# A change to a kernel

A Trainium2 kernel in Tile for eight cores. Each change is traced through the code before it is run; then its result is given, and at the end why.

## The inputs

From the reference program:

~~~python
kernel_name = 'mk_adj_resnorm_d4_adj_r2_09accc'
~~~

The reference program's inputs, by name, type and shape, before any split over the cores:

~~~text
x: bfloat16 [16, 512, 128]
adj: bfloat16 [512, 512]
L0_gnn_node_vec1: bfloat16 [512, 10]
L0_gnn_node_vec2: bfloat16 [10, 512]
L0_gnn_W: bfloat16 [896, 128]
L0_gnn_b: bfloat16 [128]
L1_gnn_W1: bfloat16 [256, 128]
L1_gnn_b1: bfloat16 [256]
L1_gnn_g1: bfloat16 [256]
L1_gnn_be1: bfloat16 [256]
L1_gnn_W2: bfloat16 [128, 256]
L1_gnn_b2: bfloat16 [128]
L1_gnn_g2: bfloat16 [128]
L1_gnn_be2: bfloat16 [128]
L2_gnn_Wg0: bfloat16 [128, 128]
L2_gnn_bg0: bfloat16 [128]
L2_gnn_Wg1: bfloat16 [128, 128]
L2_gnn_bg1: bfloat16 [128]
L2_gnn_Wih: bfloat16 [4, 512, 128]
L2_gnn_Whh: bfloat16 [4, 512, 128]
L2_gnn_bih: bfloat16 [4, 512]
L2_gnn_bhh: bfloat16 [4, 512]
L3_gnn_alpha_train: bfloat16 [512]
L3_gnn_w: bfloat16 [128, 128]
L3_gnn_d: bfloat16 [128]
L3_gnn_fc_in_w: bfloat16 [128, 128]
L3_gnn_fc_in_b: bfloat16 [128]
~~~

## The kernel

This version passes the check below.

~~~python
import math
from contextlib import ExitStack
from concourse import mybir
BF = mybir.dt.bfloat16
F32 = mybir.dt.float32
I32 = mybir.dt.int32
ALU = mybir.AluOpType
ACTF = mybir.ActivationFunctionType
AX = mybir.AxisListType
def input_shard_spec():
    return {"x": (("core_a", "core_b", "hbm"), None, None)}
def kernel(tc, ins, outs):
    nc = tc.nc
    out = outs[0]
    GROUPS = [list(range(8))]
    DT = 1.0 / 8.0
    EPS = 1e-5
    S128 = math.sqrt(128.0)
    V, A, P, TE = nc.vector, nc.scalar, nc.gpsimd, nc.tensor
    mm = nc.tensor.matmul
    GATE = [2, 0, 1, 3]
    with ExitStack() as es:
        sb = es.enter_context(tc.sbuf_pool(name="sb", bufs=1))
        wk = es.enter_context(tc.sbuf_pool(name="wk", bufs=2))
        pp = es.enter_context(tc.psum_pool(name="pp", bufs=1))
        es.enter_context(tc.manual_schedule())
        cnt = [0]
        def T(shape, dt, name):
            return sb.tile(shape, dt, name=name)
        def PS(bank, shape=(128, 512), dt=F32):
            cnt[0] += 1
            return pp.tile(list(shape), dt, name="ps%d" % cnt[0], offset=2048 * bank)
        A_sb = T([128, 4, 512], BF, "A_sb")
        xr = T([128, 2, 4, 128], BF, "xr")
        nv1 = T([128, 4, 10], BF, "nv1")
        nv2 = T([10, 512], BF, "nv2")
        W0 = T([128, 7, 128], BF, "W0")
        W1n = T([128, 2, 128], BF, "W1n")
        W2n = T([128, 256], BF, "W2n")
        Wg0 = T([128, 128], BF, "Wg0")
        Wg1 = T([128, 128], BF, "Wg1")
        Wihn = T([128, 4, 4, 128], BF, "Wihn")
        Whhn = T([128, 3, 4, 128], BF, "Whhn")
        w3 = T([128, 128], BF, "w3")
        fc = T([128, 128], BF, "fc")
        alp = T([128, 4], BF, "alp")
        b8 = T([128, 4, 128], BF, "b8")
        cols = T([128, 12], BF, "cols")
        adjv = ins["adj"].rearrange("(p t) m -> p t m", t=4)
        nc.sync.dma_start(out=nv1[:], in_=ins["L0_gnn_node_vec1"].rearrange("(p t) k -> p t k", t=4))
        nc.scalar.dma_start(out=nv2[:], in_=ins["L0_gnn_node_vec2"][:, :])
        nc.sync.dma_start(out=A_sb[:, 0:2, :], in_=adjv[:, 0:2, :])
        nc.scalar.dma_start(out=A_sb[:, 2:4, :], in_=adjv[:, 2:4, :])
        nc.sync.dma_start(out=xr[:], in_=ins["x"].rearrange("b (p t) d -> p b t d", t=4))
        nc.scalar.dma_start(out=W0[:], in_=ins["L0_gnn_W"].rearrange("(k d) o -> d k o", d=128))
        A.preload_act_table_set("natural_log_exp_and_others")
        idn = T([128, 128], BF, "idn")
        ones = T([128, 128], BF, "ones")
        nones = T([128, 1], BF, "nones")
        E4 = T([128, 4, 512], BF, "E4")
        onesw = T([128, 512], BF, "onesw")
        V.memset(idn[:], 0.0)
        V.memset(onesw[:], 1.0)
        V.memset(ones[:], 1.0)
        V.memset(E4[:], 0.0)
        V.memset(nones[:], -1.0)
        V.memset(b8[:], 0.0)
        P.affine_select(out=idn[:], in_=idn[:], compare_op=ALU.not_equal, fill=1.0, base=0,
                        pattern=[[-1, 128]], channel_multiplier=1)
        Cm = T([128, 128], BF, "Cm")
        P.tensor_scalar(Cm[:], idn[:], -1.0 / 128.0, None, ALU.add)
        P.affine_select(out=E4[:], in_=E4[:], compare_op=ALU.not_equal, fill=1.0, base=0,
                        pattern=[[1, 4], [-1, 512]], channel_multiplier=4)
        def col(name, j, n=1):
            nc.sync.dma_start(out=cols[:, j:j + n], in_=ins[name][:].rearrange("(c p) -> p c", p=128))
        col("L0_gnn_b", 0)
        nc.sync.dma_start(out=W1n[:], in_=ins["L1_gnn_W1"].rearrange("(c p) d -> p c d", p=128))
        nc.sync.dma_start(out=W2n[:], in_=ins["L1_gnn_W2"][:, :])
        nc.sync.dma_start(out=w3[:], in_=ins["L3_gnn_w"][:, :])
        col("L3_gnn_d", 9)
        nc.sync.dma_start(out=fc[:], in_=ins["L3_gnn_fc_in_w"][:, :])
        col("L1_gnn_g1", 1, 2)
        col("L1_gnn_be1", 3, 2)
        nc.sync.dma_start(out=Wihn[:], in_=ins["L2_gnn_Wih"].rearrange("q (g m) h -> m q g h", g=4))
        col("L3_gnn_fc_in_b", 10)
        col("L1_gnn_g2", 5)
        col("L1_gnn_be2", 6)
        nc.sync.dma_start(out=alp[:], in_=ins["L3_gnn_alpha_train"].rearrange("(p t) -> p t", t=4))
        nc.sync.dma_start(out=Wg0[:], in_=ins["L2_gnn_Wg0"][:, :])
        nc.sync.dma_start(out=Wg1[:], in_=ins["L2_gnn_Wg1"][:, :])
        col("L2_gnn_bg0", 7)
        col("L2_gnn_bg1", 8)
        nc.sync.dma_start(out=b8[0:4], in_=ins["L2_gnn_bih"].rearrange("q (g m) -> g q m", g=4))
        nc.sync.dma_start(out=b8[4:8], in_=ins["L2_gnn_bhh"].rearrange("q (g m) -> g q m", g=4))
        nc.sync.dma_start(out=Whhn[:], in_=ins["L2_gnn_Whh"][1:4].rearrange("q (g m) h -> m q g h", g=4))
        b0c, g1c, be1c, g2c, be2c = cols[:, 0:1], cols[:, 1:3], cols[:, 3:5], cols[:, 5:6], cols[:, 6:7]
        bg0c, bg1c, d3c, fcbc = cols[:, 7:8], cols[:, 8:9], cols[:, 9:10], cols[:, 10:11]
        def bc(ap, n=128):
            return ap.to_broadcast([128, n])
        def rep4(ap, k=4):
            return ap.unsqueeze(1).to_broadcast([ap.shape[0], k, 128])
        def rb(ap):
            return ap.unsqueeze(2).to_broadcast([128, ap.shape[1], 128])
        WihT = T([128, 4, 4, 128], BF, "WihT")
        WhhT = T([128, 3, 4, 128], BF, "WhhT")
        idf = T([128, 128], F32, "idf")
        wTf = T([128, 2, 128], F32, "wTf")
        dcl = T([128, 1], F32, "dcl")
        idc = T([128, 128], F32, "idc")
        M1 = T([128, 128], F32, "M1")
        M2 = T([128, 128], F32, "M2")
        M4 = T([128, 128], F32, "M4")
        Q = T([128, 9, 128], F32, "Q")
        fcf = T([128, 128], F32, "fcf")
        fcbf = T([128, 1], F32, "fcbf")
        ImM = T([128, 128], F32, "ImM")
        S = T([128, 8, 128], F32, "S")
        Fb = T([128, 9, 128], F32, "Fb")
        G = T([128, 9, 128], BF, "G")
        bin9 = T([128, 9], F32, "bin9")
        bef = T([128, 9, 128], F32, "bef")
        bet = T([128, 9, 128], BF, "bet")
        ind = T([128, 4, 256], BF, "ind")
        icol = T([128, 4], BF, "icol")
        Dg0 = T([128, 128], BF, "Dg0")
        ale = T([128, 4], F32, "ale")
        alcb = T([128, 4], BF, "alcb")
        PT = T([128, 4, 512], BF, "PT")
        tmpP = T([128, 4, 512], BF, "tmpP")
        CB = [float(math.comb(8, a)) for a in range(9)]
        def f_tr(W, D, q, bank, eng):
            p = PS(bank, (128, 4, 128), BF)
            for s in range(4):
                TE.transpose(p[:, s, :], W[:, q, GATE[s], :], idn[:])
            eng(out=D[:, q], in_=p[:])
        def f_c0():
            P.tensor_copy(out=idf[:], in_=idn[:])
            P.tensor_scalar(idc[:], idf[:], 1.0 - DT, None, ALU.mult)
            P.tensor_scalar(Q[:, 0, :], idf[:], -1.0 / 128.0, None, ALU.add)
            P.tensor_scalar(S[:, 7, :], Q[:, 0, :], DT, None, ALU.mult)
            for a in range(9):
                P.memset(bin9[:, a:a + 1], CB[a])
        def f_m2():
            p = PS(2, (128, 128))
            mm(p[:], lhsT=wTf[:, 1, :], rhs=wTf[:, 0, :], start=True, stop=True)
            V.scalar_tensor_tensor(out=M1[:], in0=p[:], scalar=DT, in1=idc[:], op0=ALU.mult, op1=ALU.add)
        def f_a():
            p = PS(3, (128, 2, 128))
            mm(p[:, 0, :], lhsT=M1[:], rhs=Q[:, 0, :], start=True, stop=True, skip_group_check=True)
            mm(p[:, 1, :], lhsT=M1[:], rhs=M1[:], start=True, stop=True, skip_group_check=True)
            A.copy(out=Q[:, 1, :], in_=p[:, 0, :])
            A.copy(out=M2[:], in_=p[:, 1, :])
        def f_b():
            p = PS(0, (128, 3, 128))
            mm(p[:, 0:2, :], lhsT=M2[:], rhs=Q[:, 0:2, :], start=True, stop=True, skip_group_check=True)
            mm(p[:, 2, :], lhsT=M2[:], rhs=M2[:], start=True, stop=True, skip_group_check=True)
            A.copy(out=Q[:, 2:4, :], in_=p[:, 0:2, :])
            A.copy(out=M4[:], in_=p[:, 2, :])
        def f_c():
            p = PS(1, (128, 4, 128))
            mm(p[:], lhsT=M4[:], rhs=Q[:, 0:4, :], start=True, stop=True)
            return lambda: A.copy(out=Q[:, 4:8, :], in_=p[:])
        def f_d():
            p = PS(6, (128, 128))
            mm(p[:], lhsT=M4[:], rhs=Q[:, 4, :], start=True, stop=True)
            V.tensor_copy(out=Q[:, 8, :], in_=p[:])
        def f_S(a, bank):
            p = PS(bank, (128, 128))
            mm(p[:], lhsT=ImM[:], rhs=S[:, a, :], start=True, stop=True)
            V.scalar_tensor_tensor(out=S[:, a - 1, :], in0=Q[:, 8 - a, :], scalar=DT * CB[a], in1=p[:],
                                   op0=ALU.mult, op1=ALU.add)
            if a == 1:
                P.tensor_add(out=S[:, 0, :], in0=S[:, 0, :], in1=Q[:, 0, :])
        def f_F(i, bank):
            p = PS(bank, (128, 3, 128))
            mm(p[:], lhsT=fcf[:], rhs=Q[:, 3 * i:3 * i + 3, :], start=True, stop=True)
            return lambda eng: eng(out=Fb[:, 3 * i:3 * i + 3, :], in_=p[:])
        def f_G(a):
            if a == 8:
                P.tensor_copy(out=G[:, 8, :], in_=Fb[:, 0, :])
            else:
                P.tensor_scalar(Fb[:, 8 - a, :], Fb[:, 8 - a, :], CB[a], None, ALU.mult)
                P.tensor_add(out=G[:, a, :], in0=Fb[:, 8 - a, :], in1=S[:, a, :])
        betc = T([128, 9], BF, "betc")
        def f_B0(bank):
            p = PS(bank, (128, 9))
            for k in range(9):
                mm(p[:, k:k + 1], lhsT=Q[:, k, :], rhs=fcbf[:], start=True, stop=True, skip_group_check=True)
            V.tensor_mul(out=betc[:], in0=p[:], in1=bin9[:])
        def f_B(i, bank, eng):
            p = PS(bank, (128, 3, 128))
            for j in range(3):
                mm(p[:, j, :], lhsT=bc(betc[:, 3 * i + j:3 * i + j + 1]), rhs=idn[:], start=True, stop=True,
                   skip_group_check=True)
            eng(out=bet[:, 3 * i:3 * i + 3, :], in_=p[:])
        def f_al():
            V.tensor_scalar(ale[:], ale[:], 1.0, None, ALU.add)
            V.reciprocal(ale[:], ale[:])
            V.tensor_scalar(alcb[:], ale[:], 0.5 * DT, None, ALU.mult)
        def f_ind():
            P.tensor_add(out=icol[:], in0=idn[:, 0:4], in1=idn[:, 4:8])
            for s in range(4):
                P.tensor_copy(out=ind[:, s, :], in_=bc(icol[:, GATE[s]:GATE[s] + 1], 256))
            P.tensor_mul(out=Dg0[:], in0=idn[:], in1=bc(bg0c))
        def f_PT(u):
            P.tensor_sub(out=tmpP[:, u, :], in0=AT[:, u, :], in1=E4[:, u, :])
            P.tensor_mul(out=PT[:, u, :], in0=tmpP[:, u, :], in1=al_bc[:])
        def warm(bank, n, w=512):
            p = PS(bank)
            for _ in range(n):
                mm(p[:, 0:w], lhsT=onesw[:, 0:128], rhs=onesw[:, 0:w], start=True, stop=True)
        f_c0()
        warm(7, 5, 384)
        nv1T = T([10, 4, 128], BF, "nv1T")
        p = PS(0, (128, 4, 128), BF)
        for t in range(4):
            TE.transpose(p[0:10, t, :], nv1[:, t, :], idn[:])
        V.tensor_copy(out=nv1T[:], in_=p[0:10])
        warm(7, 3, 256)
        mx = T([128, 4], F32, "mx")
        nmx = T([128, 4], F32, "nmx")
        ssum = T([128, 4], F32, "ssum")
        zs = []
        for t in range(4):
            p = PS(1 + t)
            mm(p[:], lhsT=nv1T[:, t, :], rhs=nv2[:], start=True, stop=True)
            z = T([128, 512], F32, "z%d" % t)
            V.tensor_scalar(z[:], p[:], 0.0, 0.0, ALU.max, ALU.max, accum_out=mx[:, t:t + 1])
            V.tensor_scalar(nmx[:, t:t + 1], mx[:, t:t + 1], -1.0, None, ALU.mult)
            zs.append(z)
        def expo(t):
            e = wk.tile([128, 512], BF, name="e")
            A.activation(e[:], zs[t][:], ACTF.Exp, bias=nmx[:, t:t + 1], accum_out=ssum[:, t:t + 1])
        AT = T([128, 4, 512], BF, "AT")
        pA = [PS(b, (128, 4, 128), BF) for b in (5, 6, 7, 0)]
        for t in range(4):
            for u in range(4):
                TE.transpose(pA[u][:, t, :], A_sb[:, t, u::4], idn[:])
        def evA(eng, u):
            eng(out=AT[:, u, :].rearrange("q (p t) -> q t p", t=4), in_=pA[u][:])
        expo(0)
        expo(1)
        evA(A.copy, 0)
        expo(2)
        evA(A.copy, 1)
        expo(3)
        evA(V.tensor_copy, 2)
        evA(V.tensor_copy, 3)
        xT = T([128, 2, 512], BF, "xT")
        p = PS(1, (128, 2, 4, 128), BF)
        for b in range(2):
            for t in range(4):
                TE.transpose(p[:, b, t, :], xr[:, b, t, :], idn[:])
        A.copy(out=xT[:, 0, :].rearrange("q (p t) -> q t p", t=4), in_=p[:, 0])
        pxT = p
        def bcast(cl, name, bank, eng):
            p = PS(bank)
            for t in range(4):
                mm(p[:], lhsT=bc(cl[:, t:t + 1]), rhs=E4[:, t, :], start=(t == 0), stop=(t == 3))
            r = T([128, 512], BF, name)
            eng(out=r[:], in_=p[:])
            return r
        wt = T([128, 5, 128], F32, "wt")
        P.tensor_add(out=wt[:, 0, :], in0=W0[:, 0, :], in1=idn[:])
        P.tensor_add(out=wt[:, 1:3, :], in0=W0[:, 1:3, :], in1=W0[:, 3:5, :])
        P.tensor_copy(out=wt[:, 3:5, :], in_=W0[:, 5:7, :])
        dj = T([128, 4, 128], BF, "dj")
        for t in range(4):
            P.tensor_mul(out=dj[:, t, :], in0=A_sb[:, t, t::4], in1=idn[:])
        P.tensor_scalar(dcl[:], d3c, 0.0, 1.0, ALU.max, ALU.min)
        wm = T([128, 5], F32, "wm")
        V.tensor_reduce(out=wm[:], in_=wt[:], op=ALU.add, axis=AX.X)
        V.tensor_scalar(wm[:], wm[:], -1.0 / 128.0, None, ALU.mult)
        Wc = T([128, 5, 128], BF, "Wc")
        P.tensor_tensor(out=Wc[:], in0=wt[:], in1=rb(wm[:]), op=ALU.add)
        AE = T([128, 4, 512], BF, "AE")
        for u in range(3):
            P.tensor_add(out=AE[:, u, :], in0=AT[:, u, :], in1=E4[:, u, :])
        rs = T([128, 4], F32, "rs")
        V.reciprocal(rs[:], ssum[:])
        a4 = T([128, 4], BF, "a4")
        V.tensor_mul(out=a4[:], in0=ssum[:], in1=rs[:])
        V.tensor_copy(out=xT[:, 1, :].rearrange("q (p t) -> q t p", t=4), in_=pxT[:, 1])
        s_bc = T([128, 512], BF, "s_bc")
        p = PS(2)
        for u in range(4):
            mm(p[:], lhsT=ones[:], rhs=AT[:, u, :], start=(u == 0), stop=(u == 3))
        A.copy(out=s_bc[:], in_=p[:])
        pd = PS(4, (128, 4))
        for t in range(4):
            for u in range(4):
                mm(pd[:, t:t + 1], lhsT=AT[:, u, t::4], rhs=ones[:, 0:1], start=(u == 0), stop=False)
            for u in range(4):
                mm(pd[:, t:t + 1], lhsT=A_sb[:, u, t::4], rhs=ones[:, 0:1], start=False, stop=False)
            mm(pd[:, t:t + 1], lhsT=dj[:, t, :], rhs=nones[:], start=False, stop=True)
        a_bc = bcast(a4, "a_bc", 3, A.copy)
        p_m1 = PS(1, (128, 128), BF)
        TE.transpose(p_m1[:], w3[:], idn[:])
        lnd = T([128, 4], F32, "lnd")
        dinv = T([128, 4], F32, "dinv")
        dinvb = T([128, 4], BF, "dinvb")
        A.activation(lnd[:], pd[:], ACTF.Ln, bias=1.0)
        A.activation(dinvb[:], lnd[:], ACTF.Exp, scale=-0.5)
        A.activation(dinv[:], lnd[:], ACTF.Exp, scale=-0.5)
        A.copy(out=wTf[:, 0, :], in_=p_m1[:])
        A.mul(wTf[:, 1, :], p_m1[:], dcl[:, 0:1])
        scl = T([128, 4, 2, 512], BF, "scl")
        for b in range(2):
            V.tensor_mul(out=scl[:, 0, b], in0=xT[:, b], in1=s_bc[:])
            V.tensor_mul(out=scl[:, 1, b], in0=scl[:, 0, b], in1=s_bc[:])
        for b in range(2):
            V.tensor_mul(out=scl[:, 2, b], in0=xT[:, b], in1=a_bc[:])
            V.tensor_mul(out=scl[:, 3, b], in0=scl[:, 2, b], in1=a_bc[:])
            if b == 0:
                V.tensor_add(out=AE[:, 3, :], in0=AT[:, 3, :], in1=E4[:, 3, :])
        x1 = T([128, 2, 4, 128], BF, "x1")
        x1d = T([128, 2, 4, 128], BF, "x1d")
        pl0 = [PS(5, (128, 4, 128)), PS(6, (128, 4, 128))]
        for b in range(2):
            mm(pl0[b][:], lhsT=bc(b0c), rhs=rep4(Cm[:]), start=True, stop=False, skip_group_check=True)
        def l0mm(b, ks):
            for k in ks:
                for t in range(4):
                    src = xT[:, b, t::4] if k == 0 else scl[:, k - 1, b, t::4]
                    mm(pl0[b][:, t, :], lhsT=src, rhs=Wc[:, k, :], start=False, stop=(t == 3 and k == 4),
                       skip_group_check=True)
        l0mm(0, (0,))
        l0mm(1, (0,))
        di_bc = bcast(dinvb, "di_bc", 7, A.copy)
        l0mm(0, (1, 2, 3, 4))
        l0mm(1, (1, 2, 3, 4))
        AH = T([128, 4, 512], BF, "AH")
        for u in (2, 3):
            P.tensor_mul(out=AH[:, u, :], in0=AE[:, u, :], in1=di_bc[:])
        V.tensor_mul(out=AH[:, 0:2, :], in0=AE[:, 0:2, :], in1=di_bc[:].unsqueeze(1).to_broadcast([128, 2, 512]))
        f_m2()
        P.tensor_sub(out=ImM[:], in0=idf[:], in1=M1[:])
        P.tensor_copy(out=fcf[:], in_=fc[:])
        P.tensor_copy(out=fcbf[:], in_=fcbc)
        f_ind()
        W12T = T([128, 4, 128], BF, "W12T")
        p = PS(0, (128, 4, 128), BF)
        for j, s in enumerate([W1n[:, 0, :], W1n[:, 1, :], W2n[:, 0:128], W2n[:, 128:256]]):
            TE.transpose(p[:, j, :], s, idn[:])
        pW12 = p
        def sumsq(p, n, eng, name):
            if eng is A:
                ss = T([128, n], F32, "ss" + name)
                for t in range(n):
                    j2 = wk.tile([128, 128], BF, name="j2a")
                    A.activation(j2[:], p[:, t, :], ACTF.Square, accum_out=ss[:, t:t + 1])
                return ss[:], 1.0 / 128.0
            st = T([128, n, 6], F32, "st" + name)
            mv = T([128, n, 2], F32, "mv" + name)
            for t in range(n):
                V.bn_stats(out=st[:, t, :], in_=p[:, t, :])
            for t in range(n):
                V.bn_aggr(out=mv[:, t, :], in_=st[:, t, :])
            return mv[:, :, 1], 1.0
        def rstd_act(r, ss, scale, n, name):
            l = wk.tile([128, n], F32, name="ln" + name)
            A.activation(l[:], ss, ACTF.Ln, scale=scale, bias=EPS)
            A.activation(r, l[:], ACTF.Exp, scale=-0.5)
        r0 = [T([128, 4], F32, "rl0_%d" % b) for b in range(2)]
        rd0 = [T([128, 4], F32, "rdl0_%d" % b) for b in range(2)]
        ss = [sumsq(pl0[0], 4, A, "l0"), sumsq(pl0[1], 4, V, "l0")]
        for b in range(2):
            rstd_act(r0[b][:], *ss[b], 4, "l0%d" % b)
            V.tensor_mul(out=rd0[b][:], in0=r0[b][:], in1=dinv[:])
            V.tensor_tensor(out=x1d[:, b], in0=pl0[b][:], in1=rb(rd0[b][:]), op=ALU.mult)
        A.copy(out=W12T[:], in_=pW12[:])
        f_a()
        warm(1, 4)
        snd1 = T([128, 2, 3], F32, "snd1")
        snd2 = T([128, 1, 3], F32, "snd2")
        P.memset(snd1[:], 1.0)
        P.memset(snd2[:], 1.0)
        agT = T([128, 2, 512], BF, "agT")
        pag = [PS(7), PS(0)]
        h1p = {}
        st1 = T([128, 2, 2, 6], F32, "st1")
        def agg1(b, us):
            for u in us:
                mm(pag[b][:], lhsT=x1d[:, b, u, :], rhs=AH[:, u, :], start=(u == 0), stop=(u == 3))
        def w1mm(b):
            for c in range(2):
                p = PS(3 + 2 * b + c)
                mm(p[:], lhsT=W12T[:, c, :], rhs=agT[:, b, :], start=True, stop=True)
                V.bn_stats(out=st1[:, c, b, :], in_=p[:])
                h1p[b, c] = p
        for b in range(2):
            V.tensor_tensor(out=x1[:, b], in0=pl0[b][:], in1=rb(r0[b][:]), op=ALU.mult)
        agg1(0, range(4))
        A.copy(out=agT[:, 0, :], in_=pag[0][:])
        agg1(1, range(3))
        w1mm(0)
        agg1(1, (3,))
        A.copy(out=agT[:, 1, :], in_=pag[1][:])
        A.activation(ale[:], alp[:], ACTF.Exp, scale=-1.0)
        w1mm(1)
        for c in range(2):
            V.bn_aggr(out=snd1[:, c, 1:3], in_=st1[:, c, :, :])
        def send(snd, n, name):
            rcv = T([128, 8, n, 3], F32, name)
            with tc.collective(replica_groups=GROUPS, shared_outs=[rcv[:]], sems=1) as cc:
                inc = cc.remote_dma_broadcast_einops(rcv[:].rearrange("p r c k -> p r (c k)"),
                                                     snd[:].rearrange("p c k -> p (c k)"),
                                                     remote_sem=cc.sems[0], repeat="R p f -> S p R f")
                cc.wait_inc(cc.sems[0], inc, acquire=[rcv[:]])
            return rcv
        def bn_scale(rcv, n, gam, bet, name):
            mv = T([128, n, 2], F32, name + "mv")
            for c in range(n):
                V.bn_aggr(out=mv[:, c, :], in_=rcv[:, :, c, :])
            rstd = T([128, n], F32, name + "r")
            l = T([128, n], F32, name + "l")
            A.activation(l[:], mv[:, :, 1], ACTF.Ln, bias=EPS)
            A.activation(rstd[:], l[:], ACTF.Exp, scale=-0.5)
            sc = T([128, n], F32, name + "sc")
            nsc = T([128, n], F32, name + "nsc")
            sh = T([128, n], F32, name + "sh")
            V.scalar_tensor_tensor(out=nsc[:], in0=rstd[:], scalar=-1.0, in1=gam, op0=ALU.mult, op1=ALU.mult)
            V.tensor_mul(out=sc[:], in0=rstd[:], in1=gam)
            for c in range(n):
                V.scalar_tensor_tensor(out=sh[:, c:c + 1], in0=mv[:, c, 0:1], scalar=nsc[:, c:c + 1],
                                       in1=bet[:, c:c + 1], op0=ALU.mult, op1=ALU.add)
            return sc, sh
        rcv1 = send(snd1, 2, "rcv1")
        f_tr(Wihn, WihT, 0, 1, A.copy)
        f_tr(Wihn, WihT, 1, 2, A.copy)
        f_b()
        f_tr(Wihn, WihT, 2, 7, V.tensor_copy)
        warm(1, 2)
        f_al()
        sc1, sh1 = bn_scale(rcv1, 2, g1c, be1c, "e1")
        oT = T([128, 2, 512], BF, "oT")
        st2 = T([128, 2, 6], F32, "st2")
        hh = T([128, 2, 2, 512], BF, "hh")
        hl = T([128, 2, 512], BF, "hl")
        fc_ev = f_c()
        po = [PS(7), PS(0)]
        for b in range(2):
            A.activation(hh[:, b, 0, :], h1p[b, 0][:], ACTF.Relu, bias=sh1[:, 0:1], scale=sc1[:, 0:1])
            V.tensor_scalar(hl[:, b, :], h1p[b, 1][:], sc1[:, 1:2], sh1[:, 1:2], ALU.mult, ALU.add)
            V.tensor_scalar(hh[:, b, 1, :], hl[:, b, :], 0.0, None, ALU.max)
            for c in range(2):
                mm(po[b][:], lhsT=W12T[:, 2 + c, :], rhs=hh[:, b, c, :], start=(c == 0), stop=(c == 1))
        fc_ev()
        for b in range(2):
            V.bn_stats(out=st2[:, b, :], in_=po[b][:])
            A.copy(out=oT[:, b, :], in_=po[b][:])
        V.bn_aggr(out=snd2[:, 0, 1:3], in_=st2[:])
        rcv2 = send(snd2, 1, "rcv2")
        px2 = [PS(3, (128, 4, 128)), PS(4, (128, 4, 128))]
        for b in range(2):
            mm(px2[b][:], lhsT=idn[:], rhs=x1[:, b], start=True, stop=False, skip_group_check=True)
        f_tr(Whhn, WhhT, 0, 5, V.tensor_copy)
        f_d()
        ev0 = f_F(0, 1)
        ev1 = f_F(1, 2)
        warm(5, 2)
        sc2, sh2 = bn_scale(rcv2, 1, g2c, be2c, "e2")
        ev0(A.copy)
        ev1(A.copy)
        SC = T([128, 128], BF, "SC")
        DC = T([128, 128], BF, "DC")
        V.tensor_scalar(SC[:], Cm[:], sc2[:, 0:1], None, ALU.mult)
        V.tensor_scalar(DC[:], Cm[:], sh2[:, 0:1], None, ALU.mult)
        x2 = T([128, 2, 4, 128], BF, "x2")
        for b in range(2):
            for t in range(4):
                mm(px2[b][:, t, :], lhsT=oT[:, b, t::4], rhs=SC[:], start=False, stop=False, skip_group_check=True)
            mm(px2[b][:], lhsT=ones[:], rhs=rep4(DC[:]), start=False, stop=True, skip_group_check=True)
        rx = [T([128, 4], F32, "rx2_%d" % b) for b in range(2)]
        al_bc = bcast(alcb, "al_bc", 0, V.tensor_copy)
        ev2 = f_F(2, 1)
        warm(2, 1)
        ssx = [sumsq(px2[0], 4, A, "x2"), sumsq(px2[1], 4, V, "x2")]
        for b in range(2):
            rstd_act(rx[b][:], *ssx[b], 4, "x2%d" % b)
            V.tensor_tensor(out=x2[:, b], in0=px2[b][:], in1=rb(rx[b][:]), op=ALU.mult)
        ev2(A.copy)
        hT = T([128, 2, 512], BF, "hT")
        ag = T([128, 2, 512], BF, "ag")
        h1 = T([128, 2, 512], BF, "h1")
        gr = T([128, 2, 4, 128], BF, "gr")
        pa = [PS(7), PS(2)]
        for b in range(2):
            for u in range(4):
                mm(pa[b][:], lhsT=x2[:, b, u, :], rhs=AT[:, u, :], start=(u == 0), stop=(u == 3))
            (A.copy if b == 0 else V.tensor_copy)(out=ag[:, b, :], in_=pa[b][:])
        pb = [PS(5), PS(6)]
        for b in range(2):
            mm(pb[b][:], lhsT=Dg0[:], rhs=s_bc[:], start=True, stop=False)
            mm(pb[b][:], lhsT=Wg0[:], rhs=ag[:, b, :], start=False, stop=True)
            A.activation(h1[:, b, :], pb[b][:], ACTF.Relu)
        pc = [PS(3, (128, 4, 128)), PS(4, (128, 4, 128))]
        for b in range(2):
            mm(pc[b][:], lhsT=bc(bg1c), rhs=rep4(idn[:]), start=True, stop=False, skip_group_check=True)
            for t in range(4):
                mm(pc[b][:, t, :], lhsT=h1[:, b, t::4], rhs=Wg1[:], start=False, stop=(t == 3), skip_group_check=True)
            (A.copy if b == 0 else V.tensor_copy)(out=gr[:, b], in_=pc[b][:])
        A.preload_act_table_set("sigmoid_and_others")
        pe = [PS(0), PS(1)]
        for b in range(2):
            for u in range(4):
                mm(pe[b][:], lhsT=gr[:, b, u, :], rhs=AT[:, u, :], start=(u == 0), stop=(u == 3))
            if b == 0:
                A.activation(hT[:, b, :], pe[b][:], ACTF.Relu)
            else:
                V.tensor_scalar(hT[:, b, :], pe[b][:], 0.0, None, ALU.max)
        HB = T([128, 2, 512], BF, "HB")
        units = []
        for b in range(2):
            us = []
            for half in range(2):
                sl = slice(256 * half, 256 * half + 256)
                us.append(dict(q=0, k=0, n=256, x=hT[:, b, sl], dst=HB[:, b, sl], last=True))
            for q, n, e in ((1, 256, 512), (2, 170, 510), (3, 128, 512)):
                for k in range(q + 1):
                    us.append(dict(q=q, k=k, n=n, x=HB[:, b, k:e:q + 1], dst=HB[:, b, q:e:q + 1], last=(k == q)))
            units.append(us)
        NU = len(units[0])
        def pre(b, i):
            if i >= NU:
                return
            u = units[b][i]
            n, q, k = u["n"], u["q"], u["k"]
            if q == 0:
                g = PS(2 * ((2 * i + b) % 3), (128, 4, 256))
            elif q < 3:
                g = PS(2 * (2 * b + i % 2), (128, 4, 256))
            else:
                g = PS(2 * b + i % 2, (128, 4, 128))
            u["g"] = g
            s = 3 if k == 0 else 2
            for lo, hi in ((0, 4),) if q == 3 else ((0, 2), (s, 4)):
                mm(g[:, lo:hi, 0:n], lhsT=b8[:, q, :], rhs=ind[:, lo:hi, 0:n], start=True, stop=False,
                   skip_group_check=True)
            if k > 0:
                for j in range(4):
                    mm(g[:, j, 0:n], lhsT=WihT[:, q, j, :], rhs=u["x"], start=False, stop=False, skip_group_check=True)
        def rec(b, i):
            u = units[b][i]
            g, n, q, k = u["g"], u["n"], u["q"], u["k"]
            for j in ((0, 1, 2, 3) if k else (0, 1, 3)):
                if k:
                    mm(g[:, j, 0:n], lhsT=WhhT[:, q - 1, j, :], rhs=units[b][i - 1]["h"], start=False,
                       stop=True, skip_group_check=True)
                else:
                    mm(g[:, j, 0:n], lhsT=WihT[:, q, j, :], rhs=u["x"], start=False, stop=True, skip_group_check=True)
        def gates(b, i):
            u = units[b][i]
            g, n, k = u["g"], u["n"], u["k"]
            gt = wk.tile([128, 256], BF, name="gt%d" % b)
            sg = wk.tile([128, 3, 256], BF, name="sg%d" % b)
            u["sg"] = sg
            A.activation(gt[:, 0:n], g[:, 0, 0:n], ACTF.Tanh)
            e = 3 if k else 2
            A.activation(sg[:, 0:e - 1, 0:n], g[:, 1:e, 0:n], ACTF.Sigmoid)
            c = wk.tile([128, 256], BF, name="c%d" % b)
            u["c"] = c
            if k:
                fcv = wk.tile([128, 256], BF, name="fc%d" % b)
                V.tensor_mul(out=c[:, 0:n], in0=sg[:, 0, 0:n], in1=gt[:, 0:n])
                V.tensor_mul(out=fcv[:, 0:n], in0=sg[:, 1, 0:n], in1=units[b][i - 1]["c"][:, 0:n])
                V.tensor_add(out=c[:, 0:n], in0=c[:, 0:n], in1=fcv[:, 0:n])
            else:
                V.tensor_mul(out=c[:, 0:n], in0=sg[:, 0, 0:n], in1=gt[:, 0:n])
        def outp(b, i, part=None):
            u = units[b][i]
            g, n = u["g"], u["n"]
            sg = u["sg"]
            if part != 1:
                A.activation(sg[:, 2, 0:n], g[:, 3, 0:n], ACTF.Sigmoid)
            if part == 0:
                return
            tcn = wk.tile([128, 256], BF, name="tc%d" % b)
            A.activation(tcn[:, 0:n], u["c"][:, 0:n], ACTF.Tanh)
            if u["last"]:
                V.tensor_mul(out=u["dst"], in0=sg[:, 2, 0:n], in1=tcn[:, 0:n])
            else:
                h = wk.tile([128, 256], BF, name="h%d" % b)
                V.tensor_mul(out=h[:, 0:n], in0=sg[:, 2, 0:n], in1=tcn[:, 0:n])
                u["h"] = h[:, 0:n]
        x3 = T([128, 2, 4, 128], BF, "x3")
        x3T = T([128, 2, 4, 128], BF, "x3T")
        mh = T([128, 8], F32, "mh")
        P.memset(mh[:], -0.5)
        st3 = T([128, 2, 4, 6], F32, "st3")
        mv3 = T([128, 2, 4, 2], F32, "mv3")
        ve3 = T([128, 2, 4], F32, "ve3")
        r3 = T([128, 2, 4], F32, "r3")
        p3 = {}
        def l_mm(b, ts, bank):
            p3[b, ts] = PS(bank, (128, len(ts), 128))
            for i, t in enumerate(ts):
                p = p3[b, ts][:, i, :]
                mm(p, lhsT=idn[:], rhs=x2[:, b, t, :], start=(i == 0), stop=False, skip_group_check=True)
                mm(p, lhsT=HB[:, b, t::4], rhs=Cm[:], start=False, stop=(i == len(ts) - 1), skip_group_check=True)
        def l_st(b, ts, t):
            V.bn_stats(out=st3[:, b, t, :], in_=p3[b, ts][:, t - ts[0], :])
        def l_ag(b, t):
            V.bn_aggr(out=mv3[:, b, t, :], in_=st3[:, b, t, :])
        def l_no(b, ts, t):
            V.tensor_scalar(x3[:, b, t, :], p3[b, ts][:, t - ts[0], :], r3[:, b, t:t + 1], None, ALU.mult)
        def l_tr(b, ts, bank, eng):
            p = PS(bank, (128, len(ts), 128), BF)
            for i, t in enumerate(ts):
                TE.transpose(p[:, i, :], x3[:, b, t, :], idn[:])
            eng(out=x3T[:, b, ts[0]:ts[-1] + 1, :], in_=p[:])
        T012, T3 = (0, 1, 2), (3,)
        VC = V.tensor_copy
        def fl(i, pos):
            if pos == 0:
                if i == 6:
                    f_B0(4)
                elif i == 7:
                    l_mm(0, T012, 6)
                    l_mm(1, T012, 7)
                    f_S(7, 4)
                elif i == 8:
                    f_S(5, 4)
                    l_st(1, T012, 0)
                elif i == 9:
                    f_S(3, 4)
                    f_B(1, 5, VC)
                elif i == 10:
                    f_S(1, 4)
                    l_no(0, T012, 2)
                    l_no(1, T012, 0)
            else:
                if i == 7:
                    for t in T012:
                        l_st(0, T012, t)
                    f_S(6, 5)
                elif i == 8:
                    l_st(1, T012, 1)
                    l_st(1, T012, 2)
                    for b in range(2):
                        for t in T012:
                            l_ag(b, t)
                    P.tensor_scalar(ve3[:, :, 0:3], mv3[:, :, 0:3, 1], EPS, None, ALU.add)
                    P.tensor_tensor(out=r3[:, :, 0:3], in0=ve3[:, :, 0:3],
                                    in1=mh[:, 0:6].rearrange("p (b t) -> p b t", b=2), op=ALU.pow)
                    f_S(4, 5)
                    f_B(0, 5, VC)
                elif i == 9:
                    f_S(2, 5)
                    l_no(0, T012, 0)
                    l_no(0, T012, 1)
        for u in range(4):
            f_PT(u)
        order = [(0, 0), (0, 1), (1, 0), (1, 1)]
        for b, i in order[:3]:
            pre(b, i)
            rec(b, i)
        f_tr(Wihn, WihT, 3, 6, VC)
        f_tr(Whhn, WhhT, 1, 7, VC)
        for j, (b, i) in enumerate(order):
            gates(b, i)
            outp(b, i, part=0)
            if j == 0:
                pre(1, 1)
                rec(1, 1)
                f_tr(Whhn, WhhT, 2, 6, VC)
            if j > 0:
                outp(*order[j - 1], part=1)
            if j == 2:
                pre(0, 2)
            if j == 3:
                rec(0, 2)
        outp(1, 1, part=1)
        pre(1, 2)
        for i in range(2, NU):
            if i > 2:
                rec(0, i)
            gates(0, i)
            rec(1, i)
            gates(1, i)
            pre(0, i + 1)
            pre(1, i + 1)
            fl(i, 0)
            outp(0, i)
            outp(1, i)
            fl(i, 1)
        for a in range(8, -1, -1):
            f_G(a)
        A.preload_act_table_set("natural_log_exp_and_others")
        l_tr(0, T012, 6, VC)
        l_mm(0, T3, 4)
        l_mm(1, T3, 5)
        warm(3, 3)
        l_st(0, T3, 3)
        l_st(1, T3, 3)
        l_ag(0, 3)
        l_ag(1, 3)
        l_no(1, T012, 1)
        l_no(1, T012, 2)
        A.activation(ve3[:, :, 3], mv3[:, :, 3, 1], ACTF.Ln, bias=EPS)
        A.activation(r3[:, :, 3], ve3[:, :, 3], ACTF.Exp, scale=-0.5)
        l_no(0, T3, 3)
        l_no(1, T3, 3)
        l_tr(1, T012, 7, A.copy)
        l_tr(0, T3, 6, A.copy)
        l_tr(1, T3, 7, A.copy)
        f_B(2, 5, VC)
        fin = T([128, 2, 4, 128], BF, "fin")
        every = T([128, 8, 2, 4, 128], BF, "every")
        outv = out.rearrange("(r b) (p t) d -> b p r t d", b=2, t=4)
        for b in range(2):
            Zp = None
            for a in range(8, -1, -1):
                base = 4 * b + 2 * (a % 2)
                ps = [PS(base + h, (128, 2, 128)) for h in range(2)]
                def tl(t):
                    return ps[t // 2][:, t % 2, :]
                for t in range(4):
                    mm(tl(t), lhsT=x3T[:, b, t, :], rhs=G[:, a, :], start=(t % 2 == 0), stop=(a == 8),
                       skip_group_check=True)
                if a < 8:
                    order = [(u, t) for u in (0, 1) for t in range(3)]
                    order += [(u, t) for u in (2, 3) for t in range(2)]
                    order += [(u, 2) for u in (2, 3)] + [(u, 3) for u in range(4)]
                    for u, t in order:
                        mm(tl(t), lhsT=PT[:, u, t::4], rhs=Zp[:, u, :], start=False, stop=(u == 3),
                           skip_group_check=True)
                Z = wk.tile([128, 4, 128], BF if a > 0 else F32, name="Z%d" % (a > 0))
                for h in range(2):
                    V.tensor_tensor(out=Z[:, 2 * h:2 * h + 2, :], in0=ps[h][:], in1=rep4(bet[:, 8 - a, :], 2), op=ALU.add)
                Zp = Z
            sf = T([128, 4], F32, "sf%d" % b)
            rf = T([128, 4], F32, "rf%d" % b)
            for t in range(4):
                j2 = wk.tile([128, 128], BF, name="j3%d" % (t % 2))
                if t < 2:
                    A.activation(j2[:], Zp[:, t, :], ACTF.Square, accum_out=sf[:, t:t + 1])
                else:
                    V.scalar_tensor_tensor(out=j2[:], in0=Zp[:, t, :], scalar=1.0, in1=Zp[:, t, :], op0=ALU.mult,
                                           op1=ALU.mult, accum_out=sf[:, t:t + 1])
            rstd_act(rf[:], sf[:], 1.0 / 128.0, 4, "f")
            for t in range(4):
                if t < 2:
                    V.tensor_scalar(fin[:, b, t, :], Zp[:, t, :], rf[:, t:t + 1], None, ALU.mult)
                else:
                    A.mul(fin[:, b, t, :], Zp[:, t, :], rf[:, t:t + 1])
            with tc.collective(replica_groups=GROUPS, shared_outs=[every[:, :, b]], sems=1) as cc:
                inc = cc.remote_dma_broadcast_einops(every[:, :, b].rearrange("p r t d -> p r (t d)"),
                                                     fin[:, b].rearrange("p t d -> p (t d)"),
                                                     remote_sem=cc.sems[0], repeat="R p f -> S p R f")
                cc.wait_inc(cc.sems[0], inc, acquire=[every[:, :, b]])
            for hf in range(2):
                rr = slice(4 * hf, 4 * hf + 4)
                (nc.sync if hf == 0 or b == 0 else nc.scalar).dma_start(out=outv[b][:, rr], in_=every[:, rr, b])
~~~

## The check

Each version is built for the chip and then run in the instruction-level simulator with its race detector on. The run must end, and the outputs must be finite and agree with the reference within bounds. A version can fail by a data race, a semaphore race, a deadlock, NaN or inf, wrong values, a read of memory that it has not written, or a refusal by the build. The simulator fills memory that was never written with NaN and refuses most reads of bytes that still belong to an earlier tile. Tile gives a tile its slot at its first write; tiles of one tag take their slots in the order in which the code first writes them, while other ready work may be reordered; a deadlock over slots is found when the kernel is built. The race detector takes semaphore waits and drains, with what follows from them, as order. Queue order serves between TensorE's matmuls and transposes, except in the row-tile case below; on another engine it does not order a compute instruction's write after an earlier compute instruction's read, whatever the distance. It also counts as data races, when nothing orders them, two engines on one PSUM bank and 32-partition quadrant, reads included; two matmuls from different row tiles of one tiling mode into one bank and quadrant; and two Pool instructions in which different Q7 cores both read or both write the same 16 partitions, the cores being counted from each operand's start partition. A wait on an engine's compute instruction covers its earlier compute instructions. Most reads of SBUF or PSUM bytes last written under another tensor's name are refused, padding included.

## Change 1, to the kernel above

~~~diff
--- before.py
+++ after.py
@@ -132,7 +132,7 @@
             p = PS(bank, (128, 4, 128), BF)
             for s in range(4):
                 TE.transpose(p[:, s, :], W[:, q, GATE[s], :], idn[:])
-            eng(out=D[:, q], in_=p[:])
+            return lambda e=eng: e(out=D[:, q], in_=p[:])
         def f_c0():
             P.tensor_copy(out=idf[:], in_=idn[:])
             P.tensor_scalar(idc[:], idf[:], 1.0 - DT, None, ALU.mult)
@@ -157,7 +157,7 @@
             A.copy(out=Q[:, 2:4, :], in_=p[:, 0:2, :])
             A.copy(out=M4[:], in_=p[:, 2, :])
         def f_c():
-            p = PS(1, (128, 4, 128))
+            p = PS(2, (128, 4, 128))
             mm(p[:], lhsT=M4[:], rhs=Q[:, 0:4, :], start=True, stop=True)
             return lambda: A.copy(out=Q[:, 4:8, :], in_=p[:])
         def f_d():
@@ -167,10 +167,12 @@
         def f_S(a, bank):
             p = PS(bank, (128, 128))
             mm(p[:], lhsT=ImM[:], rhs=S[:, a, :], start=True, stop=True)
-            V.scalar_tensor_tensor(out=S[:, a - 1, :], in0=Q[:, 8 - a, :], scalar=DT * CB[a], in1=p[:],
-                                   op0=ALU.mult, op1=ALU.add)
-            if a == 1:
-                P.tensor_add(out=S[:, 0, :], in0=S[:, 0, :], in1=Q[:, 0, :])
+            def ev():
+                V.scalar_tensor_tensor(out=S[:, a - 1, :], in0=Q[:, 8 - a, :], scalar=DT * CB[a], in1=p[:],
+                                       op0=ALU.mult, op1=ALU.add)
+                if a == 1:
+                    P.tensor_add(out=S[:, 0, :], in0=S[:, 0, :], in1=Q[:, 0, :])
+            return ev
         def f_F(i, bank):
             p = PS(bank, (128, 3, 128))
             mm(p[:], lhsT=fcf[:], rhs=Q[:, 3 * i:3 * i + 3, :], start=True, stop=True)
@@ -182,11 +184,12 @@
                 P.tensor_scalar(Fb[:, 8 - a, :], Fb[:, 8 - a, :], CB[a], None, ALU.mult)
                 P.tensor_add(out=G[:, a, :], in0=Fb[:, 8 - a, :], in1=S[:, a, :])
         betc = T([128, 9], BF, "betc")
+        Qb = T([128, 9, 128], BF, "Qb")
         def f_B0(bank):
             p = PS(bank, (128, 9))
             for k in range(9):
-                mm(p[:, k:k + 1], lhsT=Q[:, k, :], rhs=fcbf[:], start=True, stop=True, skip_group_check=True)
-            V.tensor_mul(out=betc[:], in0=p[:], in1=bin9[:])
+                mm(p[:, k:k + 1], lhsT=Qb[:, k, :], rhs=fcbc, start=True, stop=True, skip_group_check=True)
+            return lambda: V.tensor_mul(out=betc[:], in0=p[:], in1=bin9[:])
         def f_B(i, bank, eng):
             p = PS(bank, (128, 3, 128))
             for j in range(3):
@@ -396,6 +399,7 @@
         w1mm(0)
         agg1(1, (3,))
         A.copy(out=agT[:, 1, :], in_=pag[1][:])
+        evS = f_S(7, 1)
         A.activation(ale[:], alp[:], ACTF.Exp, scale=-1.0)
         w1mm(1)
         for c in range(2):
@@ -408,10 +412,11 @@
                                                      remote_sem=cc.sems[0], repeat="R p f -> S p R f")
                 cc.wait_inc(cc.sems[0], inc, acquire=[rcv[:]])
             return rcv
-        def bn_scale(rcv, n, gam, bet, name):
+        def bn_scale(rcv, n, gam, bet, name, mid):
             mv = T([128, n, 2], F32, name + "mv")
             for c in range(n):
                 V.bn_aggr(out=mv[:, c, :], in_=rcv[:, :, c, :])
+            mid()
             rstd = T([128, n], F32, name + "r")
             l = T([128, n], F32, name + "l")
             A.activation(l[:], mv[:, :, 1], ACTF.Ln, bias=EPS)
@@ -426,18 +431,23 @@
                                        in1=bet[:, c:c + 1], op0=ALU.mult, op1=ALU.add)
             return sc, sh
         rcv1 = send(snd1, 2, "rcv1")
-        f_tr(Wihn, WihT, 0, 1, A.copy)
-        f_tr(Wihn, WihT, 1, 2, A.copy)
+        evS()
+        evt0 = f_tr(Wihn, WihT, 0, 1, A.copy)
+        evt1 = f_tr(Wihn, WihT, 1, 2, A.copy)
+        evt0()
         f_b()
-        f_tr(Wihn, WihT, 2, 7, V.tensor_copy)
-        warm(1, 2)
+        evt1()
+        evt = f_tr(Wihn, WihT, 2, 7, V.tensor_copy)
+        evt()
         f_al()
-        sc1, sh1 = bn_scale(rcv1, 2, g1c, be1c, "e1")
+        evS = f_S(6, 1)
+        warm(2, 2)
+        fc_ev = f_c()
+        sc1, sh1 = bn_scale(rcv1, 2, g1c, be1c, "e1", evS)
         oT = T([128, 2, 512], BF, "oT")
         st2 = T([128, 2, 6], F32, "st2")
         hh = T([128, 2, 2, 512], BF, "hh")
         hl = T([128, 2, 512], BF, "hl")
-        fc_ev = f_c()
         po = [PS(7), PS(0)]
         for b in range(2):
             A.activation(hh[:, b, 0, :], h1p[b, 0][:], ACTF.Relu, bias=sh1[:, 0:1], scale=sc1[:, 0:1])
@@ -446,26 +456,32 @@
             for c in range(2):
                 mm(po[b][:], lhsT=W12T[:, 2 + c, :], rhs=hh[:, b, c, :], start=(c == 0), stop=(c == 1))
         fc_ev()
+        evS = f_S(5, 1)
         for b in range(2):
             V.bn_stats(out=st2[:, b, :], in_=po[b][:])
             A.copy(out=oT[:, b, :], in_=po[b][:])
         V.bn_aggr(out=snd2[:, 0, 1:3], in_=st2[:])
         rcv2 = send(snd2, 1, "rcv2")
+        evS()
         px2 = [PS(3, (128, 4, 128)), PS(4, (128, 4, 128))]
         for b in range(2):
             mm(px2[b][:], lhsT=idn[:], rhs=x1[:, b], start=True, stop=False, skip_group_check=True)
-        f_tr(Whhn, WhhT, 0, 5, V.tensor_copy)
+        f_tr(Whhn, WhhT, 0, 5, V.tensor_copy)()
         f_d()
         ev0 = f_F(0, 1)
+        evS = f_S(4, 5)
         ev1 = f_F(1, 2)
-        warm(5, 2)
-        sc2, sh2 = bn_scale(rcv2, 1, g2c, be2c, "e2")
+        warm(6, 2)
+        sc2, sh2 = bn_scale(rcv2, 1, g2c, be2c, "e2", evS)
         ev0(A.copy)
         ev1(A.copy)
         SC = T([128, 128], BF, "SC")
         DC = T([128, 128], BF, "DC")
         V.tensor_scalar(SC[:], Cm[:], sc2[:, 0:1], None, ALU.mult)
         V.tensor_scalar(DC[:], Cm[:], sh2[:, 0:1], None, ALU.mult)
+        evS = f_S(3, 5)
+        evS()
+        P.tensor_copy(out=Qb[:], in_=Q[:])
         x2 = T([128, 2, 4, 128], BF, "x2")
         for b in range(2):
             for t in range(4):
@@ -473,18 +489,22 @@
             mm(px2[b][:], lhsT=ones[:], rhs=rep4(DC[:]), start=False, stop=True, skip_group_check=True)
         rx = [T([128, 4], F32, "rx2_%d" % b) for b in range(2)]
         al_bc = bcast(alcb, "al_bc", 0, V.tensor_copy)
+        evS = f_S(2, 5)
         ev2 = f_F(2, 1)
-        warm(2, 1)
+        evB0 = f_B0(2)
         ssx = [sumsq(px2[0], 4, A, "x2"), sumsq(px2[1], 4, V, "x2")]
         for b in range(2):
             rstd_act(rx[b][:], *ssx[b], 4, "x2%d" % b)
             V.tensor_tensor(out=x2[:, b], in0=px2[b][:], in1=rb(rx[b][:]), op=ALU.mult)
-        ev2(A.copy)
+            if b == 0:
+                ev2(A.copy)
+        evS()
+        evB0()
         hT = T([128, 2, 512], BF, "hT")
         ag = T([128, 2, 512], BF, "ag")
         h1 = T([128, 2, 512], BF, "h1")
         gr = T([128, 2, 4, 128], BF, "gr")
-        pa = [PS(7), PS(2)]
+        pa = [PS(7), PS(0)]
         for b in range(2):
             for u in range(4):
                 mm(pa[b][:], lhsT=x2[:, b, u, :], rhs=AT[:, u, :], start=(u == 0), stop=(u == 3))
@@ -494,6 +514,7 @@
             mm(pb[b][:], lhsT=Dg0[:], rhs=s_bc[:], start=True, stop=False)
             mm(pb[b][:], lhsT=Wg0[:], rhs=ag[:, b, :], start=False, stop=True)
             A.activation(h1[:, b, :], pb[b][:], ACTF.Relu)
+        f_S(1, 2)()
         pc = [PS(3, (128, 4, 128)), PS(4, (128, 4, 128))]
         for b in range(2):
             mm(pc[b][:], lhsT=bc(bg1c), rhs=rep4(idn[:]), start=True, stop=False, skip_group_check=True)
@@ -613,27 +634,19 @@
         VC = V.tensor_copy
         def fl(i, pos):
             if pos == 0:
-                if i == 6:
-                    f_B0(4)
-                elif i == 7:
+                if i == 7:
                     l_mm(0, T012, 6)
                     l_mm(1, T012, 7)
-                    f_S(7, 4)
                 elif i == 8:
-                    f_S(5, 4)
                     l_st(1, T012, 0)
-                elif i == 9:
-                    f_S(3, 4)
-                    f_B(1, 5, VC)
                 elif i == 10:
-                    f_S(1, 4)
                     l_no(0, T012, 2)
                     l_no(1, T012, 0)
             else:
                 if i == 7:
                     for t in T012:
                         l_st(0, T012, t)
-                    f_S(6, 5)
+                    f_B(0, 5, VC)
                 elif i == 8:
                     l_st(1, T012, 1)
                     l_st(1, T012, 2)
@@ -643,30 +656,36 @@
                     P.tensor_scalar(ve3[:, :, 0:3], mv3[:, :, 0:3, 1], EPS, None, ALU.add)
                     P.tensor_tensor(out=r3[:, :, 0:3], in0=ve3[:, :, 0:3],
                                     in1=mh[:, 0:6].rearrange("p (b t) -> p b t", b=2), op=ALU.pow)
-                    f_S(4, 5)
-                    f_B(0, 5, VC)
+                    f_B(1, 5, VC)
                 elif i == 9:
-                    f_S(2, 5)
                     l_no(0, T012, 0)
                     l_no(0, T012, 1)
+                    f_B(2, 5, VC)
         for u in range(4):
             f_PT(u)
+        for a in range(8, -1, -1):
+            f_G(a)
         order = [(0, 0), (0, 1), (1, 0), (1, 1)]
         for b, i in order[:3]:
             pre(b, i)
             rec(b, i)
-        f_tr(Wihn, WihT, 3, 6, VC)
-        f_tr(Whhn, WhhT, 1, 7, VC)
+        e1 = f_tr(Wihn, WihT, 3, 6, VC)
+        e2 = f_tr(Whhn, WhhT, 1, 7, VC)
         for j, (b, i) in enumerate(order):
             gates(b, i)
             outp(b, i, part=0)
             if j == 0:
+                e1()
                 pre(1, 1)
                 rec(1, 1)
-                f_tr(Whhn, WhhT, 2, 6, VC)
+                e3 = f_tr(Whhn, WhhT, 2, 6, VC)
+                warm(7, 5)
+            if j == 1:
+                e2()
             if j > 0:
                 outp(*order[j - 1], part=1)
             if j == 2:
+                e3()
                 pre(0, 2)
             if j == 3:
                 rec(0, 2)
@@ -684,8 +703,6 @@
             outp(0, i)
             outp(1, i)
             fl(i, 1)
-        for a in range(8, -1, -1):
-            f_G(a)
         A.preload_act_table_set("natural_log_exp_and_others")
         l_tr(0, T012, 6, VC)
         l_mm(0, T3, 4)
@@ -704,7 +721,6 @@
         l_tr(1, T012, 7, A.copy)
         l_tr(0, T3, 6, A.copy)
         l_tr(1, T3, 7, A.copy)
-        f_B(2, 5, VC)
         fin = T([128, 2, 4, 128], BF, "fin")
         every = T([128, 8, 2, 4, 128], BF, "every")
         outv = out.rearrange("(r b) (p t) d -> b p r t d", b=2, t=4)
~~~

### Trace

1. Hunks, in order.
 - `f_tr` returns a closure instead of evacuating.
 - `f_c` moves from bank 1 to bank 2.
 - `f_S` returns `ev`.
 - `Qb` is a new BF tile [128, 9, 128]. `f_B0` reads `Qb` and `fcbc`, and returns a closure.
 - `f_S(7, 1)` goes before `w1mm(1)`.
 - `bn_scale` takes `mid`.
 - The rcv1 wait is refilled using banks 1, 2 and 7.
 - `f_S(5, 1)`, `f_S(4, 5)`, `warm(6, 2)`, `f_S(3, 5)` and the Pool copy to `Qb` come around rcv2.
 - `f_S(2, 5)`, `f_B0(2)` and an earlier `ev2` follow. `pa[1]` moves from bank 2 to bank 0, and `f_S(1, 2)` is added.
 - `fl` loses `f_B0` and every `f_S`. It runs `f_B(0)`, `f_B(1)`, `f_B(2)` on bank 5 at i = 7, 8, 9.
 - `f_G` moves ahead of the recurrence.
 - e1, e2, e3 are deferred, with `warm(7, 5)` between them.
 - The old tail `f_G` and `f_B(2)` are removed.

2. Does every caller of the three changed helpers run the returned closure?
 - f_tr: evt0, evt1 and evt are called, `f_tr(Whhn, WhhT, 0, 5, V.tensor_copy)()` is called in place, and e1, e2, e3 are called at j = 0, 1, 2.
 - f_S: 7 by `evS()` after rcv1, 6 inside `bn_scale(..., evS)`, 5 after rcv2, 4 inside the second `bn_scale`, 3 at once, 2 after the x2 loop, 1 by `f_S(1, 2)()`.
 - f_B0: `evB0()`.
 - `p`, `a`, `D` and `q` are locals of each call, so rebinding `evS` does not mix them. None is lost.

3. Is the S chain fed in order?
 - `f_S(7)` reads ImM and S[7] (Pool, early), and its ev reads Q[1], written by `f_a` before agg1. It writes S[6].
 - 6 is issued after `evS()` and reads Q[2], which `f_b` has written. It writes S[5] in the first `mid`.
 - 5 follows that and reads Q[3].
 - 4 reads S[4] after `evS()`, and Q[4] from `fc_ev()`, already called.
 - 3 comes after the second `mid` and reads Q[5]. 2 reads S[2] and Q[6].
 - 1 reads S[1] after `evS()` and Q[7], then Pool adds Q[0] to S[0].
 - Each operand is written in the text before its read, so Tile's access history supplies the semaphores.

4. Bank 1 through the rcv phases: `warm(1, 4)`, f_S(7) read by evS, f_tr(0) read by evt0, f_S(6) read by `mid`, f_S(5) read by evS, f_F(0) read by ev0, f_F(2) read by ev2, then pe[1]. Each new tile comes after the last reader of the old one.

5. Bank 2: M1's product, f_tr(1) read by `evt1()`, `warm(2, 2)`, f_c read by `fc_ev()`, f_F(1) read by ev1, f_B0 read by `evB0()`, f_S(1) read at once. `pa[1]` left this bank for bank 0, whose al_bc tile was copied out by V inside `bcast`. pe[0] later takes bank 0 after the copy to `ag`.

6. Banks 5 and 6: h1p[1, 0] and h1p[1, 1] are consumed by the hh and hl lines. Bank 5 then has f_tr(Whhn 0), f_S(4), f_S(3), f_S(2) and pb[0], each read before the next. Bank 6 has f_d, copied by V, then `warm(6, 2)`, then pb[1].

7. Who writes `Qb` before `f_B0`? `P.tensor_copy(out=Qb[:], in_=Q[:])` follows all writers: Q[0] by Pool, 1 by f_a, 2:4 by f_b, 4:8 by fc_ev, 8 by f_d. Both are SBUF, legal for Pool. The matmul has stationary [128, 128] BF and moving `fcbc` [128, 1] BF, with fp32 out in columns k. Each `start=True` clears bits in bank 2 but not data, and every column is one finished group, so no partial sum is lost. The new bf16 rounding of Q precedes a product already rounded to the BF `betc`; it adds error of the same order.

8. `f_G` moved up: for a = 8 it copies Fb[0]; for a = 0 it reads Fb[8] and S[0]. ev0, ev1 and ev2 filled Fb, and f_S(1) finished S. Nothing writes either afterwards, and `f_F` does not read them.

9. `fl`: f_B at i = 7, pos 1, uses bank 5. q = 2 tiles with b = 1 sit at `2 * (2 * b + i % 2)`, so unit 6 holds banks 4-5 and is last read by outp(1, 6) in trip 6. Units 7 to 10 sit in banks 0 to 3, l_mm in 6 and 7. f_B(0), f_B(1), f_B(2) each end with their V copy, and `l_mm(1, T3, 5)` comes afterwards. Columns 0:3, 3:6 and 6:9 of `bet` are all filled before the final loop.

10. Recurrence banks, q = 0: `2*((2*i+b)%3)` gives (0,0) banks 0-1, (0,1) 4-5, (1,0) 2-3, (1,1) 0-1. e1 owns bank 6 and e2 bank 7. At j = 0: e1 reads bank 6, pre(1,1) takes 0-1 after the two reads of (0,0), and e3's transposes take bank 6.

11. Then `warm(7, 5)` opens a new tile on bank 7 while e2's tile has not been read; `e2()` stands at j = 1. Can e2 read the warm product, or an outdated name? Tile generates a release per tile that depends on all accessors, so the warm tile's first write waits for V's copy in e2. The same shape occurs at j = 2: pre(0,2) takes banks 0-1 ahead of gates(1,1), which reads the old tile there at j = 3. The wait follows from the release, not from text order.

12. Does that wait close a cycle? TensorE stops at warm until e2. Before e2, V has the multiply of gates(0,0), e1, and the multiply of gates(0,1). ScalarE feeds them from (0,0) and (0,1), whose rec matmuls were issued before the f_tr calls. The transposes for e2 are also earlier on TensorE. Nothing before e2 needs a TensorE instruction after warm, so the wait ends. The pre(0,2) wait on gates(1,1) needs rec(1,1), issued before warm: also acyclic.

13. Transposed weights in time: WhhT[1] (e2) and WihT[3] (e1) are first used in q = 2 and q = 3. WhhT[2] (e3, j = 2) serves q = 3. Bank 6 next goes to unit (1,3), pre'd in the main loop after e3.

14. Space: Qb adds 2304 bytes per partition. The largest tiles (every 16 KiB, scl 8 KiB, the four z tiles 8 KiB together, many of 4 KiB) leave the total well under 208 KiB.

15. Weighing: no lost closure, no stale read, no open bank overlap except bank 7 at warm. The riskiest access is that `warm(7, 5)` ahead of `e2()`; the release depending on all accessors closes it, with no cycle in step 12. The forecast is a pass; the residual risk is how the builder treats that overlap.

Verdict before the run: it passes the check (chance of passing: 85 in 100).

### Result

The version passed the check.

## Why change 1 passed

A near version read memory that it had not written, or went out of bounds:

~~~text
concourse.bass_interp.WorkerFailure: Worker process crashed during simulation: 1 (exit code 1), 2 (exit code 1), 3 (exit code 1), 4 (exit code 1), 5 (exit code 1), 6 (exit code 1), 7 (exit code 1), 8 (exit code 1)
Worker 1 raised RuntimeError: Attempt to read data for sbuf tensor bet_185 (id: 45) accessed memory that's uninitialized
(The other workers' errors are in this exception's `raised`, and on stderr.)
~~~

From that version to this one:

~~~diff
--- before.py
+++ after.py
@@ -661,4 +661,5 @@
                     l_no(0, T012, 0)
                     l_no(0, T012, 1)
+                    f_B(2, 5, VC)
         for u in range(4):
             f_PT(u)
~~~

The change deletes the tail call `f_B(2, 5, VC)` and puts the same call into `fl` at `i == 9`. This is now the only writer of `bet[:, 6:9, :]`, because `f_B` fills `bet[:, 3 * i:3 * i + 3, :]`, so `f_B(0)` and `f_B(1)` cover slices 0 to 5. The final loop reads `rep4(bet[:, 8 - a, :], 2)` for `a` from 8 to 0, which is slices 0 to 8. The call runs in time: each batch has 2 + 2 + 3 + 4 = 11 units, so `range(2, NU)` reaches 9, and the final loop stands after that loop. Its source is ready too: `evB0()` writes all nine columns of `betc` before the recurrence.

The near version lacks only that line. Slices 0 to 5 serve `a` = 8 to 3. At `a == 2` the add needs slice 6, which nothing wrote, and worker 1 reports a read of `bet_185` that is "uninitialized". The message names the tensor but not the instruction, so that add is the likely one. The rule is the check's: a version can fail by a read of memory that it has not written. In the kernel before the change, the tail call `f_B(2, 5, VC)` supplied these slices.

On a chip. No chip run of this version is shown, and a pass in the simulator leaves that open.

The trace in hindsight. Step 9 decided it: "Columns 0:3, 3:6 and 6:9 of `bet` are all filled before the final loop" is exactly what the near version breaks, though step 15 ranked bank 7 as the riskiest place.

Step 10 is false at "after the two reads of (0,0)". There are three ScalarE reads of that tile: `g[:, 0, 0:n]` and `g[:, 1:e, 0:n]` in `gates`, and `g[:, 3, 0:n]` in `outp` with `part=0`. All three precede `pre(1, 1)`, so its conclusion stands.

Step 15 is false at "no open bank overlap except bank 7 at warm". Step 11 itself names another: `pre(0, 2)` opens banks 0-1 before `gates(1, 1)` reads the old tile there. A third is in trip 6, where `pre(0, 7)` opens bank 1 before `outp(0, 6)` reads `g[:, 3, 0:n]` in it. Both are in the kernel before the change too, and both versions passed.

Step 8's "Nothing writes either afterwards" holds only outside `f_G`, which itself scales `Fb[:, 8 - a, :]` in place. Each call touches only its own slice of `Fb`, so the move is still sound.

Step 14 formed no total. The result settles for this check the doubts about space, about `warm(7, 5)` ahead of `e2()`, and about accuracy with `Qb` in bf16. No second fault was named.

To carry over. When a change moves calls that each fill one part of a tile into branches of a scheduled loop, list the slices every remaining call writes, check that each branch is reached, and compare them with all slices the later loop reads.
